# A change to a kernel

A Trainium2 kernel in raw Bass. Each change is traced through the code before it is run; then its result is given, and at the end why.

## The inputs

From the reference program:

~~~python
kernel_name = 'mk_adaln_ffn_d4_seqx_r4_1634b2'
~~~

The reference program's inputs, by name, type and shape:

~~~text
x: float32 [2, 1024, 256]
cond_8: float32 [2, 8]
L0_cond_W_up: float32 [8, 512, 256]
L0_cond_b_up: float32 [8, 512]
L0_cond_W_gate: float32 [8, 512, 256]
L0_cond_b_gate: float32 [8, 512]
L0_cond_W_down: float32 [8, 256, 512]
L0_cond_b_down: float32 [8, 256]
L0_ffn_w_q: float32 [2048, 256]
L0_ffn_keys: float32 [8, 64, 2, 128]
L0_ffn_expert_down: float32 [4096, 256]
L0_ffn_expert_up: float32 [4096, 256]
L0_ffn_norm_w: float32 [256]
L1_cond_W_base: float32 [256, 256]
L1_cond_b_base: float32 [256]
L1_cond_As: float32 [8, 16, 256]
L1_cond_Bs: float32 [8, 256, 16]
L1_ffn_base_W: float32 [256, 256]
L1_ffn_base_b: float32 [256]
L1_ffn_shared_A: float32 [16, 256]
L1_ffn_shared_B: float32 [256, 16]
L1_ffn_routed_A: float32 [6, 16, 256]
L1_ffn_routed_B: float32 [6, 256, 16]
L1_ffn_router_W: float32 [6, 256]
L1_ffn_router_b: float32 [6]
L2_cond_skill_gate: float32 [8, 256, 1024]
L2_cond_skill_up: float32 [8, 256, 1024]
L2_cond_skill_down: float32 [8, 1024, 256]
L2_cond_shared_gate: float32 [256, 1024]
L2_cond_shared_up: float32 [256, 1024]
L2_cond_shared_down: float32 [1024, 256]
L2_ffn_w_gate: float32 [768, 256]
L2_ffn_w_up: float32 [768, 256]
L2_ffn_w_down: float32 [256, 768]
L3_cond_weight: float32 [8, 256, 256]
L3_cond_mask: float32 [256, 256]
L3_cond_bias: float32 [256]
L3_ffn_in_proj_w: float32 [768, 256]
L3_ffn_in_proj_b: float32 [768]
L3_ffn_out_proj_w: float32 [256, 256]
L3_ffn_out_proj_b: float32 [256]
L3_ffn_ln1_g: float32 [256]
L3_ffn_ln1_b: float32 [256]
L3_ffn_ln2_g: float32 [256]
L3_ffn_ln2_b: float32 [256]
L3_ffn_wg: float32 [256, 8]
L3_ffn_w1: float32 [8, 256, 1024]
L3_ffn_b1: float32 [8, 1024]
L3_ffn_w2: float32 [8, 1024, 256]
L3_ffn_b2: float32 [8, 256]
~~~

## The kernel

This version passes the check below. Parts that the changes do not touch are left out, as marked.

~~~python
from contextlib import ExitStack
import concourse.bass as bass
from concourse import mybir
F32 = mybir.dt.float32
U32 = mybir.dt.uint32
ALU = mybir.AluOpType
ACT = mybir.ActivationFunctionType
AX_X = mybir.AxisListType.X
P = 128
B, S, D = 2, 1024, 256
T = B * S
C = D // P
BLK = 512
NBLK = T // BLK
BPB = S // BLK
# ... lines 16 to 18 left out
HEADS, DK, TOPK, NKEYS = 8, 128, 8, 64
NEXP = NKEYS * NKEYS
NG = 2 * HEADS
SLOTS = HEADS * TOPK
TPB = BLK // P
NJ = NEXP // P
# ... lines 25 to 40 left out
class Steps:
    def __init__(self, sem, base=0):
        self.sem, self.base, self.n = sem, base, 0
    def did(self, instruction):
        instruction.then_inc(self.sem, 1)
        self.n += 1
    def settle(self, engine):
        engine.wait_ge(self.sem, self.base + self.n)
class Stage:
    def __init__(self, nc, name):
        self.nc, self.name, self.ctx = nc, name, ExitStack()
    def __enter__(self):
        self.ctx.__enter__()
        return self
    def __exit__(self, *e):
        return self.ctx.__exit__(*e)
    def sb(self, name, shape, dt=F32):
        return self.ctx.enter_context(self.nc.sbuf_tensor(f"{self.name}_{name}", shape, dt))
    def ps(self, name, shape):
        return self.ctx.enter_context(self.nc.psum_tensor(f"{self.name}_{name}", shape, F32))
    def sem(self, name):
        return self.ctx.enter_context(self.nc.semaphore(f"{self.name}_{name}"))
    def block(self):
        return self.ctx.enter_context(self.nc.Block())
def setup(nc, a, g):
    with Stage(nc, "setup") as st:
        sb, sem = st.sb, st.sem
# ... lines 68 to 79 left out
        ps_pair = st.ps("ps_pair", [P, 2 * B])
        loads = sem("loads")
        ident_step = sem("ident_step")
        consts = sem("consts")
# ... lines 84 to 92 left out
        @block.gpsimd
        def _(pool):
            pool.memset(g.ident[:], 0.0).then_inc(ident_step, 1)
            pool.wait_ge(ident_step, 1)
            pool.affine_select(out=g.ident[:], in_=g.ident[:], compare_op=ALU.not_equal, fill=1.0, base=0,
                               pattern=[[-1, P]], channel_multiplier=1).then_inc(ident_step, 1)
            for t, v in ((g.mean_w[:], 1.0 / D), (g.eps[:, 0:1], 1e-6), (g.eps[:, 1:2], 1e-5)):
                pool.memset(t, v).then_inc(consts, 1)
# ... lines 101 to 110 stand in the diff
            s.did(dve.memset(ones_row[:], 1.0))
            dve.wait_ge(loads, 32)
            for b in range(B):
                e = slice(8 * b, 8 * b + 8)
                s.did(dve.max(top[:, e], cond_row[:, e]))
            s.settle(dve)
            for b in range(B):
                e = slice(8 * b, 8 * b + 8)
# ... lines 119 to 125 left out
            for b in range(B):
                e = slice(8 * b, 8 * b + 8)
                s.did(dve.tensor_scalar(prob[:, e], ex[:, e], two[:, b:b + 1], None, ALU.mult))
            s.settle(dve)
            for b in range(B):
                e = slice(8 * b, 8 * b + 8)
                s.did(dve.max(ptop[:, e], prob[:, e]))
            s.settle(dve)
            for b in range(B):
                e = slice(8 * b, 8 * b + 8)
                s.did(dve.max_index(g.pair_idx[:, e], ptop[:, e], prob[:, e]))
                s.did(dve.tensor_tensor(total[:, b:b + 1], ptop[:, 8 * b:8 * b + 1], ptop[:, 8 * b + 1:8 * b + 2], ALU.add))
# ... lines 138 to 141 left out
            for b in range(B):
                s.did(dve.tensor_scalar(wpair[:, 2 * b:2 * b + 2], ptop[:, 8 * b:8 * b + 2], two[:, b:b + 1], None, ALU.mult))
            s.settle(dve)
            s.did(dve.tensor_scalar(wlarge[:], wpair[:], 1.0 - 1.0 / 12, None, ALU.mult))
            s.settle(dve)
            dve.scalar_tensor_tensor(out=wpair[:], in0=wpair[:], scalar=1.0 / 12, in1=wlarge[:],
                                     op0=ALU.mult, op1=ALU.add).then_inc(pair_ready, 1)
# ... lines 149 to 152 left out
        def _(act):
            act.wait_ge(d, 7)
            for b in range(B):
                e = slice(8 * b, 8 * b + 8)
# ... lines 157 to 161 left out
def keys_fold(nc, a, g):
    with Stage(nc, "fold") as st:
        ps = st.ps("ps", [P, C, NG * NKEYS])
# ... lines 165 to 167 left out
        def _(pe):
            for c in range(C):
                for q in range(NG):
                    mm = pe.matmul(ps[:, c, q * NKEYS:(q + 1) * NKEYS], g.wq[:, q, c * P:(c + 1) * P], g.keys[:, q, :],
# ... lines 172 to 174 left out
        def _(dve):
            for c in range(C):
                dve.wait_ge(folded, c + 1)
                dve.tensor_copy(g.key_map[:, c, :], ps[:, c, :]).then_inc(copied, 1)
            dve.wait_ge(copied, C)
def swiglu(nc, a, g):
    with Stage(nc, "swiglu") as st:
        sb, ps, sem = st.sb, st.ps, st.sem
# ... lines 183 to 201 left out
        wload, nload, xload, ahead = sem("wload"), sem("nload"), sem("xload"), sem("ahead")
# ... lines 203 to 207 left out
        def _(sp):
            sp.dma_start(norm_w[:], a["norm_w"]).then_inc(nload, 16)
            sp.dma_start(x[:], a["x"]).then_inc(xload, 16)
            for b in range(B):
# ... lines 212 to 214 left out
                sp.dma_start(w[:], a["cond0"][bass.ds(e, 1), :, :].rearrange("a p n -> p (a n)")).then_inc(wload, 16)
# ... lines 216 to 220 left out
        def _(pe):
            pe.sem_inc(down_ready, 1)
            pe.wait_ge(xload, 16)
            with pe.Fori(0, B) as b:
                pe.wait_ge(wload, b * 16 + 16)
                for k in range(BPB):
                    q = b * BPB + k
                    for m in range(M0):
                        for weight, bank, free, ready in ((w_up, ps_u, su_done, up_ready), (w_gate, ps_g, hid_done, gate_ready)):
                            pe.wait_ge(free, q * M0 + m + 1)
                            for c in range(C):
                                mm = pe.matmul(bank[m % 2][:], weight[:, c, m * P:(m + 1) * P], x[:, c, bass.ds(q * BLK, BLK)],
# ... lines 233 to 247 left out
        def _(act):
            act.sem_inc(su_done, 2)
            act.sem_inc(ms_done, 1)
            act.sem_inc(xc_done, 1)
            with act.Fori(0, B) as b:
# ... lines 253 to 268 left out
        def _(dve):
            dve.sem_inc(hid_done, 2)
            dve.sem_inc(xn_done, 1)
            dve.wait_ge(nload, 16)
            with dve.Fori(0, B) as b:
                dve.wait_ge(wload, b * 16 + 16)
                for k in range(BPB):
                    q = b * BPB + k
                    dve.wait_ge(down_ready, q * C + 1)
                    for m in range(M0):
                        dve.wait_ge(su_done, q * M0 + m + 3)
                        dve.wait_ge(gate_ready, q * M0 + m + 1)
                        dve.scalar_tensor_tensor(out=hid[:, m, :], in0=ps_g[m % 2][:], scalar=b_gate[:, m:m + 1], in1=su[:, m, :],
                                                 op0=ALU.add, op1=ALU.mult).then_inc(hid_done, 1)
                    dve.wait_ge(ms_done, q + 2)
                    dve.reciprocal(rms[:], ms[:]).then_inc(rms_done, 1)
                    dve.wait_ge(rms_done, q + 1)
                    for c in range(C):
                        dve.scalar_tensor_tensor(out=g.x[:, c, bass.ds(q * BLK, BLK)], in0=xc[:, c, :], scalar=norm_w[:, c:c + 1],
                                                 in1=rms[:], op0=ALU.mult, op1=ALU.mult).then_inc(xn_done, 1)
            dve.wait_ge(xn_done, NBLK * C + 1)
# ... lines 290 to 308 stand in the diff
        i8 = sb("i8", [P, NG, 8], U32)
        i8f = sb("i8f", [P, NG, 8])
        sums = sb("sums", [P, HEADS, 8, 8])
        f8 = sb("f8", [P, SLOTS])
# ... lines 313 to 347 stand in the diff
                n = i * PT + t
                if t == 0:
                    pe.wait_ge(xt_done, i + 1)
                pe.wait_ge(sim_read, n)
                for h in range(2):
                    for c in range(C):
                        mm = pe.matmul(ps_s[:, h, :], xt[:, c, t * P:(t + 1) * P],
                                       g.key_map[:, c, h * BLK:(h + 1) * BLK], start=(c == 0), stop=(c == C - 1))
                mm.then_inc(sim_ready, 1)
            def turn(i, t):
                n = i * PT + t
                pe.wait_ge(codes_done, n + 1)
                pe.wait_ge(kept, n * 6)
                flat = codes[:].rearrange("p a k -> p (a k)")
                pe.transpose(ps_t[:, 0:P], flat[:, 0:P], g.ident[:])
                pe.transpose(ps_t[0:SLOTS, P:2 * P], flat[:, P:P + SLOTS], g.ident[:]).then_inc(turned, 1)
            def act_rows(i, group):
                n = i * NGRP + group
                pe.wait_ge(gelu_done, n)
                for r in range(2):
                    j = 2 * group + r
                    for c in range(C):
                        mm = pe.matmul(ps_h[group % 2][:, r, :], down[:, c, j * P:(j + 1) * P],
                                       g.x[:, c, bass.ds(i * PB, PB)], start=(c == 0), stop=(c == C - 1))
                mm.then_inc(h_ready, 1)
            def weigh(i, c):
# ... lines 374 to 385 stand in the diff
                    weigh(i, c)
# ... lines 387 to 397 stand in the diff
                pe.wait_ge(x_done, i)
                for c in range(C):
                    for j in range(NJ):
                        mm = pe.matmul(ps_o[:, c, :], up[:, j, c * P:(c + 1) * P], hg[half][:, j, :],
                                       start=(j == 0), stop=(j == NJ - 1))
                        if c == 0 and j == NJ // 2 and first:
                            turn(i + 1, 1)
                        if c == 0 and j == NJ // 2 and route:
                            scores(i + 2, 1)
                        if c == 1 and j == 2 and route:
                            turn(i + 2, 0)
                mm.then_inc(o_ready, 1)
            scores(0, 0)
            for group in range(NGRP):
                act_rows(0, group)
                if group == 3:
                    scores(0, 1)
                if group == 5:
                    turn(0, 0)
            turn(0, 1)
            work(0, 0, first=True)
            with pe.Fori(0, NPB // 2 - 2) as r:
                work(r * 2 + 1, 1)
                work(r * 2 + 2, 0)
            work(NPB - 3, 1)
            work(NPB - 2, 0, route=False)
            work(NPB - 1, 1, more=False, route=False)
        @block.scalar
        def _(act):
            def stage_x(i):
                act.activation(xt[:], g.x[:, :, bass.ds(i * PB, PB)], ACT.Copy).then_inc(xt_done, 1)
            def gelu(i, half, group):
                act.wait_ge(h_ready, i * NGRP + group + 1)
                act.activation(hg[half][:, 2 * group:2 * group + 2, :], ps_h[group % 2][:], ACT.Gelu).then_inc(gelu_done, 1)
            def keep(i, half, t):
                act.wait_ge(turned, i * PT + t + 1)
                for z in range(2):
                    r, f, col = slice(64 * z, 64 * z + 64), 64 * z, slice(64 * t, 64 * t + 64)
                    act.activation(slots[half][r, 0, col], ps_t[0:64, f:f + 64], ACT.Copy).then_inc(kept, 1)
                    act.activation(slots[half][r, 1, col], ps_t[64:128, f:f + 64], ACT.Copy).then_inc(kept, 1)
                    act.activation(slots[half][r, 2, col], ps_t[0:64, P + f:P + f + 64], ACT.Copy).then_inc(kept, 1)
            def slots_free(i):
                act.wait_ge(a_done, (i - 1) * CHUNKS)
                act.wait_ge(b_done, (i - 1) * CHUNKS)
            def ahead(i, half, route=True):
                slots_free(i)
                keep(i, half, 0)
                act.wait_ge(o_ready, i - 1)
                for group in range(NGRP):
# ... lines 447 to 453 stand in the diff
            stage_x(0)
            for group in range(NGRP):
                gelu(0, 0, group)
                if group == 5:
                    keep(0, 0, 0)
            keep(0, 0, 1)
            act.wait_ge(sim_ready, PT)
# ... lines 461 to 469 stand in the diff
            with act.Fori(0, NPB // 2 - 2) as r:
                ahead(r * 2 + 2, 0)
                ahead(r * 2 + 3, 1)
            ahead(NPB - 2, 0)
            ahead(NPB - 1, 1, route=False)
        @block.gpsimd
        def _(pool):
# ... lines 477 to 483 stand in the diff
                    for c in range(CHUNKS):
                        weights((r * 2 + half) * CHUNKS + c, c, half)
        @block.vector
        def _(dve):
            def pick(i, t):
                n = i * PT + t
                s = Steps(vstep, n * per_tile)
                groups = [ps_s[:, j // 8, (j % 8) * NKEYS:(j % 8 + 1) * NKEYS] for j in range(NG)]
                pair = s8[:].rearrange("p (h two) k -> p h two k", two=2)
                cand = sums[:].rearrange("p h a b -> p h (a b)")
                dve.wait_ge(sim_ready, n + 1)
                dve.sem_inc(seen, 1)
                for j in range(NG // 2):
                    s.did(dve.max(s8[:, j, :], groups[j]))
                yield
                for j in range(NG // 2, NG):
                    s.did(dve.max(s8[:, j, :], groups[j]))
                yield
                s.settle(dve)
                dve.sem_inc(seen, 1)
                for j in range(NG // 2):
                    dve.max_index(i8[:, j, :], s8[:, j, :], groups[j])
                yield
                for j in range(NG // 2, NG - 1):
                    dve.max_index(i8[:, j, :], s8[:, j, :], groups[j])
                dve.max_index(i8[:, NG - 1, :], s8[:, NG - 1, :], groups[NG - 1]).then_inc(sim_read, 1)
                s.did(dve.tensor_tensor(sums[:], pair[:, :, 0, :].unsqueeze(3).to_broadcast([P, HEADS, 8, 8]),
                                        pair[:, :, 1, :].unsqueeze(2).to_broadcast([P, HEADS, 8, 8]), ALU.add))
                yield
                s.settle(dve)
                dve.sem_inc(seen, 1)
                for h in range(HEADS):
# ... lines 516 to 518 left out
                dve.sem_inc(seen, 1)
                for h in range(HEADS):
                    s.did(dve.max_index(p8[:, h * 8:h * 8 + 8], f8[:, h * 8:h * 8 + 8], cand[:, h, :]))
                s.settle(dve)
                s.did(dve.tensor_copy(i8f[:], i8[:]))
                s.did(dve.tensor_scalar(rank[:, 0, :], p8[:], 3, None, ALU.logical_shift_right))
                s.did(dve.tensor_scalar(rank[:, 1, :], p8[:], 7, None, ALU.bitwise_and))
                s.settle(dve)
                s.did(dve.tensor_copy(rankf[:], rank[:]))
                yield
# ... lines 529 to 541 stand in the diff
                s.did(dve.tensor_copy(ju[:], ij[:, 1, :]))
                s.settle(dve)
                s.did(dve.tensor_scalar(jb[:, 0, :], ju[:], 1, None, ALU.bitwise_and))
                s.did(dve.tensor_scalar(jb[:, 1, :], ju[:], 1, None, ALU.logical_shift_right))
                s.settle(dve)
                s.did(dve.tensor_copy(jf[:], jb[:]))
                s.settle(dve)
                dve.wait_ge(turned, n)
                s.did(dve.tensor_copy(codes[:, 1, :], jf[:, 1, :]))
                s.did(dve.tensor_scalar(codes[:, 2, :], f8[:], 0.0, None, ALU.max))
                dve.scalar_tensor_tensor(out=codes[:, 0, :], in0=jf[:, 0, :], scalar=64.0, in1=ij[:, 0, :],
                                         op0=ALU.mult, op1=ALU.add).then_inc(codes_done, 1)
                dve.wait_ge(codes_done, n + 1)
                assert s.n == per_tile, s.n
                yield
            def build(i, c, half):
# ... lines 558 to 572 stand in the diff
                    if not (last and at >= CHUNKS):
# ... lines 574 to 584 stand in the diff
                    t0 = c // CPT * P + c % CPT * PAIRS
# ... lines 586 to 592 stand in the diff
                            pass
            dve.sem_inc(p_done, 1)
            for t in range(PT):
                for _ in pick(0, t):
# ... lines 597 to 610 stand in the diff
        sb, ps, sem = st.sb, st.ps, st.sem
        a_rows = sb("a_rows", [P, D])
        b_rows = sb("b_rows", [P, D])
        w_rep = sb("w_rep", [P, B])
        b_scaled = [sb(f"b_scaled{b}", [P, D]) for b in range(B)]
        w_base = sb("w_base", [P, C, D])
        w_eff = [sb(f"w_eff{b}", [P, C, D]) for b in range(B)]
        cols = sb("cols", [P, 2 * C])
# ... lines 619 to 638 left out
        ps_a = ps("ps_a", [P, C, BLK])
        ps_l = ps("ps_l", [P, T // P, 8])
        ps_h = ps("ps_h", [P, BLK])
        ps_o = [ps(f"ps_o{i}", [P, C, BLK]) for i in range(2)]
# ... lines 643 to 646 left out
        wide_done, w_ready, hw_done, o_ready, x_done = sem("wide_done"), sem("w_ready"), sem("hw_done"), sem("o_ready"), sem("x_done")
# ... lines 648 to 653 left out
        blocks = [slice(q * BLK, (q + 1) * BLK) for q in range(NBLK)]
        @block.sync
        def _(sp):
# ... lines 657 to 660 left out
            sp.dma_start(g.skill[:], a["skills"][bass.ds(e, 1), :, :].rearrange("a p n -> p (a n)")).then_inc(ahead, 16)
# ... lines 662 to 669 left out
        def _(pe):
# ... lines 671 to 698 left out
            def base(q):
                if q >= 2:
                    pe.wait_ge(x_done, (q - 1) * C)
# ... lines 702 to 705 left out
            def spread(q):
# ... lines 707 to 710 left out
                mm.then_inc(w_ready, 1)
# ... lines 712 to 726 left out
            for q in range(NBLK):
# ... lines 728 to 732 left out
                mm.then_inc(o_ready, 1)
# ... lines 734 to 751 left out
        def _(dve):
# ... lines 753 to 759 left out
            for b in range(B):
                dve.tensor_scalar(b_scaled[b][:], b_rows[:], w_rep[:, b:b + 1], 2.0, ALU.mult, ALU.mult).then_inc(scaled, 1)
            for b in range(B):
                dve.wait_ge(fold_ready, b + 1)
                dve.tensor_tensor(w_eff[b][:], ps_a[:, :, 0:D], w_base[:], ALU.add).then_inc(w_done, 1)
# ... lines 765 to 783 left out
            dve.tensor_copy(wide[:, :, 0:E1 * R1].rearrange("p t (e r) -> p t e r", r=R1),
                            sparse[:].unsqueeze(3).to_broadcast([P, tiles, E1, R1])).then_inc(wide_done, 1)
            def weighted(q):
                dve.wait_ge(w_ready, q + 1)
                dve.wait_ge(hs_done, q + 1)
                if q >= 2:
                    dve.wait_ge(o_ready, q - 1)
                dve.tensor_tensor(hw[q % 2][:], ps_h[0:R1ALL, :], hs[:, blocks[q]], ALU.mult).then_inc(hw_done, 1)
            weighted(0)
            for q in range(NBLK):
                if q + 1 < NBLK:
                    weighted(q + 1)
                dve.wait_ge(o_ready, q + 1)
                for m in range(C):
                    xs = g.x[:, m, blocks[q]]
                    dve.scalar_tensor_tensor(out=xs, in0=ps_o[q % 2][:, m, :], scalar=cols[:, C + m:C + m + 1], in1=xs,
                                             op0=ALU.add, op1=ALU.add).then_inc(x_done, 1)
            dve.wait_ge(x_done, NBLK * C)
NQW = C * Q2
NQB = 3 * NQW // QB
class FourBits:
# ... lines 805 to 807 left out
    def scales(self, dve):
        dve.tensor_reduce(self.peak[:], self.w[:], AX_X, ALU.max, apply_absolute_value=True).then_inc(self.scaled, 1)
        dve.wait_ge(self.scaled, 1)
        dve.tensor_scalar(self.scale[:], self.peak[:], 1.0 / 7, 1e-12, ALU.mult, ALU.max).then_inc(self.scaled, 1)
        dve.wait_ge(self.scaled, 2)
        dve.reciprocal(self.inv[:], self.scale[:]).then_inc(self.scaled, 1)
    def rounded(self, pool):
# ... lines 815 to 817 left out
        pool.tensor_tensor(w, w, self.inv[:].unsqueeze(2).to_broadcast(wide), ALU.mult).then_inc(self.step, 1)
        pool.wait_ge(self.step, 1)
        pool.tensor_scalar(w, w, ROUND, ROUND, ALU.add, ALU.subtract).then_inc(self.step, 1)
# ... lines 821 to 823 left out
        pool.tensor_tensor(w, w, self.scale[:].unsqueeze(2).to_broadcast(wide), ALU.mult).then_inc(self.step, 1)
        pool.wait_ge(self.step, 4)
def skills(nc, a, g):
    with Stage(nc, "skills") as st:
        sb, ps, sem = st.sb, st.ps, st.sem
# ... lines 829 to 846 left out
        def _(sp):
            sp.sem_inc(wload[0], 16)
            for b in range(B):
                for s in range(2):
# ... lines 851 to 854 left out
                    sp.dma_start(w[s][:], a["skills"][bass.ds(e, 1), :, :].rearrange("a p n -> p (a n)")).then_inc(wload[s], 16)
# ... lines 856 to 860 left out
        def _(pe):
            pe.sem_inc(d_ready, 1)
# ... lines 863 to 888 left out
        def _(act):
            act.sem_inc(gelu_done, 2)
            act.sem_inc(y_done, 1)
            with act.Fori(0, B) as b:
# ... lines 893 to 898 left out
                for k in range(BPB):
                    for c in range(C):
                        act.activation(g.y[:, c, bass.ds((b * BPB + k) * BLK, BLK)], acc[k][c][:], ACT.Copy).then_inc(y_done, 1)
            act.wait_ge(y_done, NBLK * C + 1)
        @block.vector
        def _(dve):
            dve.sem_inc(hid_done, 2)
            four.scales(dve)
            with dve.Fori(0, B) as b:
                for j, (s, k, m) in enumerate(plan):
# ... lines 909 to 916 left out
                    dve.scalar_tensor_tensor(out=hid[j % 4][:], in0=ps_u[j % 2][:], scalar=scale, in1=act_g[j % 2][:],
                                             op0=ALU.mult, op1=ALU.mult).then_inc(hid_done, 1)
def weights4(nc, a, g):
    with Stage(nc, "weights4") as st:
        ps, sem = st.ps, st.sem
# ... lines 922 to 945 left out
def quant_ffn(nc, a, g):
    with Stage(nc, "quant") as st:
        sb, ps, sem = st.sb, st.ps, st.sem
# ... lines 949 to 964 left out
        sig_done, sigq_done, x_done, d_ready = sem("sig_done"), sem("sigq_done"), sem("x_done"), sem("d_ready")
# ... lines 966 to 995 left out
        def _(dve):
# ... lines 997 to 1013 left out
            for m in range(MQ):
# ... lines 1015 to 1020 left out
                dve.tensor_tensor(gate[:, m, :], gate[:, m, :], u, ALU.mult).then_inc(sigq_done, 1)
# ... lines 1022 to 1036 left out
            for q in range(NBLK):
                for c in range(C):
                    dve.wait_ge(d_ready, q * C + c + 1)
                    xs = g.x[:, c, q * BLK:(q + 1) * BLK]
                    dve.tensor_tensor(xs, ps_m[(q * C + c) % 8][:], xs, ALU.add).then_inc(x_done, 1)
            dve.wait_ge(x_done, NBLK * C)
        @block.gpsimd
        def _(pool):
# ... lines 1045 to 1059 left out
            for n in range(5):
                pool.wait_ge(vstep, marks["top", n])
                pool.partition_all_reduce(alltop[:, n:n + 1], top[:, n:n + 1], P, bass.bass_isa.ReduceOp.max).then_inc(spread, 1)
# ... lines 1063 to 1120 left out
def attend(nc, a, g):
    with Stage(nc, "attend") as st:
        sb, ps, sem = st.sb, st.ps, st.sem
# ... lines 1124 to 1139 left out
        first = [(b, k, m) for k in range(BPB) for b in range(B) for m in range(C)]
# ... lines 1141 to 1163 left out
        def _(pe):
# ... lines 1165 to 1173 left out
            def part(r, kind, source):
                for m in range(C):
                    n = kept(r, kind, m)
                    col = (C + m) * P if kind == 0 else (2 * C + m) * P
# ... lines 1178 to 1252 left out
        def _(dve):
# ... lines 1254 to 1258 left out
            def multiply(r):
                for j, (m, l) in enumerate(pairs):
# ... lines 1261 to 1266 left out
                    dve.scalar_tensor_tensor(out=prod[n % 4][:], in0=ps_q[n % 2][:], scalar=b_in[:, m:m + 1],
                                             in1=dk[:, m, r * BLK:(r + 1) * BLK], op0=ALU.add, op1=ALU.mult).then_inc(prod_done, 1)
            def mix(r):
                for j, (m, l) in enumerate(pairs):
# ... lines 1271 to 1273 left out
                    dve.tensor_tensor(share[n % 4][:], share[n % 4][:], dv[:, m, r * BLK:(r + 1) * BLK], ALU.mult).then_inc(mix_done, 1)
                    dve.wait_ge(mix_done, n + 1)
                    dve.tensor_tensor(g.o[:, m, l * S + r * BLK:l * S + (r + 1) * BLK], share[n % 4][:],
                                      v1[:, m, r * BLK:(r + 1) * BLK], ALU.add).then_inc(o_done, 1)
# ... lines 1278 to 1284 left out
def experts(nc, a, g):
    with Stage(nc, "experts") as st:
        sb, ps, sem = st.sb, st.ps, st.sem
# ... lines 1288 to 1291 left out
        ps_w = [ps(f"ps_w{i}", [P, C, D]) for i in range(2)]
# ... lines 1293 to 1322 left out
        def _(dve):
# ... lines 1324 to 1327 left out
            for e in range(E3):
                if e >= WRING:
                    dve.wait_ge(loads[e % WRING], 32 * (e // WRING))
                for f in range(n_f):
                    bias = b1[:, f * E3 + e:f * E3 + e + 1]
                    if f == 0:
                        dve.tensor_scalar(part[:, e, :], w2[e % WRING][:, f, :], bias, None, ALU.mult).then_inc(b_step, 1)
                    else:
                        dve.wait_ge(b_step, e * n_f + f)
                        dve.scalar_tensor_tensor(out=part[:, e, :], in0=w2[e % WRING][:, f, :], scalar=bias, in1=part[:, e, :],
                                                 op0=ALU.mult, op1=ALU.add).then_inc(b_step, 1)
                dve.wait_ge(folded, e + 1)
                dve.tensor_copy(g.w12[:, :, e, :], ps_w[e % 2][:]).then_inc(kept, 1)
            dve.wait_ge(summed, 1)
            dve.tensor_tensor(g.c12[:], ps_c[0:E3, :], b2[:], ALU.add).then_inc(kept, 1)
# ... lines 1343 to 1345 left out
def tail(nc, a, g, out):
    with Stage(nc, "tail") as st:
        sb, ps, sem = st.sb, st.ps, st.sem
# ... lines 1349 to 1362 left out
        before = sb("before", [P, NT + 1, E3])
# ... lines 1364 to 1378 left out
        ps_o = free[2][:].rearrange("p (c n) -> p c n", c=C)
        ps_h = free[3]
        bank = [ps_n[0], ps_n[1], ps_t[0], ps_t[1]]
        presets, vstep, astep, y_done, x_done = sem("presets"), sem("vstep"), sem("astep"), sem("y_done"), sem("x_done")
# ... lines 1383 to 1389 left out
        sd2_done, o_ready, o_done = sem("sd2_done"), sem("o_ready"), sem("o_done")
# ... lines 1391 to 1396 left out
        def _(pool):
# ... lines 1398 to 1400 left out
            pool.affine_select(out=upto[:], in_=upto[:], compare_op=ALU.is_ge, fill=0.0, base=0,
                               pattern=[[1, P]], channel_multiplier=-1).then_inc(presets, 1)
            pool.wait_ge(presets, 3)
            pool.wait_ge(spread_done, 1)
            for p in range(NPAIR):
                y = y1t[:, 2 * p:2 * p + 2, :]
                pool.wait_ge(n_done, p + 1)
                pool.tensor_tensor(y, nrm[p % 2][:], affine[:, 0, :].unsqueeze(1).to_broadcast([P, 2, D]), ALU.mult).then_inc(y1t_step, 1)
                pool.wait_ge(y1t_step, 2 * p + 1)
                pool.tensor_tensor(y, y, affine[:, 1, :].unsqueeze(1).to_broadcast([P, 2, D]), ALU.add).then_inc(y1t_step, 1)
            pool.wait_ge(y1t_step, 2 * NPAIR)
        @block.vector
        def _(dve):
# ... lines 1414 to 1451 left out
            def count(p):
# ... lines 1453 to 1455 left out
                of = slice(2 * p, 2 * p + 2)
# ... lines 1457 to 1485 left out
            def finish(t):
                dve.wait_ge(sd2_done, t + 1)
                then(dve.reciprocal(sd[:, 1, t:t + 1], sd[:, 1, t:t + 1]))
                if t >= 2:
                    dve.wait_ge(o_ready, t - 1)
                s.did(normalize(1, t, n2[t % 2][:], acc[t % 2][:]))
                marks["n2", t] = s.n
            def give(p):
                dve.wait_ge(o_ready, 2 * p + 2)
                if p >= 2:
                    dve.wait_ge(stored[p % 2], 16 * (p // 2))
                dve.wait_ge(x_done, (p // 2 + 1) * C)
                for c in range(C):
                    dve.scalar_tensor_tensor(out=o[p % 2][:, c, :], in0=ps_o[:, c, :], scalar=g.cols2[:, c:c + 1],
                                             in1=g.x[:, c, tokens(2 * p, pair)], op0=ALU.mult, op1=ALU.add).then_inc(o_done, 1)
            for k in range(2):
                for c in range(C):
                    col = (k + 1) * C + c
# ... lines 1504 to 1531 left out
        def _(pe):
# ... lines 1533 to 1543 left out
            def turn(p):
                pe.wait_ge(n_done, p + 1)
                if p >= 2:
                    pe.wait_ge(y1f_done, (p - 1) * C)
                for c in range(C):
                    for i in range(2):
                        mm = pe.transpose(ps_t[p % 2][:, c, i * P:(i + 1) * P], nrm[p % 2][:, i, c * P:(c + 1) * P], g.ident[:])
                mm.then_inc(t_ready, 1)
# ... lines 1552 to 1584 left out
            def give(t):
# ... lines 1586 to 1590 left out
                mm.then_inc(o_ready, 1)
# ... lines 1592 to 1623 left out
        def _(act):
# ... lines 1625 to 1628 left out
            def outcome(q):
                for c in range(C):
                    x = g.x[:, c, q * BLK:(q + 1) * BLK]
                    act.activation(x, x, ACT.Identity, bias=g.cols2[:, C + c:C + c + 1]).then_inc(x_done, 1)
            def deviation(p):
                act.wait_ge(vstep, marks["stats", 0, p])
                act.activation(sd[:, 0, 2 * p:2 * p + 2].unsqueeze(2), mv[:, 0, 2 * p:2 * p + 2, 1:2], ACT.Sqrt,
# ... lines 1636 to 1678 left out
def program(nc, a, out):
    g = Held()
    with ExitStack() as ctx:
        g.x = ctx.enter_context(nc.sbuf_tensor("all_x", [P, C, T], F32))
        g.cond_all = ctx.enter_context(nc.sbuf_tensor("all_cond_all", [P, B * E8], F32))
        g.best = ctx.enter_context(nc.sbuf_tensor("all_best", [1, B * 8], U32))
        g.pair_idx = ctx.enter_context(nc.sbuf_tensor("all_pair_idx", [1, B * 8], U32))
        g.pair_w = ctx.enter_context(nc.sbuf_tensor("all_pair_w", [P, 2 * B], F32))
        g.ident = ctx.enter_context(nc.sbuf_tensor("all_ident", [P, P], F32))
# ... lines 1688 to 1694 stand in the diff
            g.down = layer.enter_context(nc.sbuf_tensor("layer0_down", [P, C, NEXP], F32))
            g.up = layer.enter_context(nc.sbuf_tensor("layer0_up", [P, NJ, D], F32))
            with ExitStack() as routing:
                g.wq = routing.enter_context(nc.sbuf_tensor("layer0_wq", [P, NG, D], F32))
                g.keys = routing.enter_context(nc.sbuf_tensor("layer0_keys", [P, NG, NKEYS], F32))
                swiglu(nc, a, g)
                keys_fold(nc, a, g)
            peer(nc, a, g)
        g.y = ctx.enter_context(nc.sbuf_tensor("layers_y", [P, C, T], F32))
        g.b_bot = ctx.enter_context(nc.sbuf_tensor("layer3_b_bot", [P, C], F32))
        g.o = ctx.enter_context(nc.sbuf_tensor("layer3_o", [P, C, T], F32))
        g.wb = ctx.enter_context(nc.sbuf_tensor("layer3_wb", [P, B, C * D], F32))
        g.w_in = ctx.enter_context(nc.sbuf_tensor("layer3_w_in", [P, C, 3 * D], F32))
        g.b_in = ctx.enter_context(nc.sbuf_tensor("layer3_b_in", [P, NQKV], F32))
        with ExitStack() as layer:
            g.qw = layer.enter_context(nc.sbuf_tensor("layer2_qw", [P, 3 * NQW], F32))
            with ExitStack() as four:
                g.q4 = four.enter_context(nc.sbuf_tensor("layer2_q4", [P, NQB, QB], F32))
                g.skill = four.enter_context(nc.sbuf_tensor("layer2_skill", [P, SKILL], F32))
# ... lines 1714 to 1717 left out
        g.w12 = ctx.enter_context(nc.sbuf_tensor("layer3_w12", [P, C, E3, D], F32))
        g.c12 = ctx.enter_context(nc.sbuf_tensor("layer3_c12", [E3, D], F32))
        g.w_out = ctx.enter_context(nc.sbuf_tensor("layer3_w_out", [P, C, D], F32))
        g.wg = ctx.enter_context(nc.sbuf_tensor("layer3_wg", [P, C, E3], F32))
        g.cols = ctx.enter_context(nc.sbuf_tensor("layer3_cols", [P, 3 * C], F32))
        g.cols2 = ctx.enter_context(nc.sbuf_tensor("layer3_cols2", [P, 2 * C], F32))
        with ExitStack() as folds:
            g.b1 = folds.enter_context(nc.sbuf_tensor("layer3_b1", [P, FF // P * E3], F32))
            g.b2 = folds.enter_context(nc.sbuf_tensor("layer3_b2", [E3, D], F32))
            g.w1 = [folds.enter_context(nc.sbuf_tensor(f"layer3_w1_{i}", [P, FF // P, D], F32)) for i in range(WRING)]
            g.w2 = [folds.enter_context(nc.sbuf_tensor(f"layer3_w2_{i}", [P, FF // P, D], F32)) for i in range(WRING)]
# ... lines 1729 to 1735 left out
def lay_out(np, z):
    def turn(name):
        return z[name].swapaxes(-1, -2)
# ... lines 1739 to 1742 left out
    return {
        "x": rows(z["x"].reshape(T, D).T),
        "cond": z["cond_8"],
        "cond0": np.concatenate(
            [flat(rows(turn("L0_cond_W_" + k)), 2) for k in ("up", "gate", "down")]
# ... lines 1748 to 1756 left out
        "l1_wbase": rows(turn("L1_cond_W_base")),
        "l1_cols": np.concatenate([columns(z["L1_cond_b_base"]), columns(z["L1_ffn_base_b"])], axis=-1),
        "l1_basew": rows(turn("L1_ffn_base_W")),
        "l1_ra": rows(np.concatenate([z["L1_ffn_routed_A"].reshape(E1 * R1, D), z["L1_ffn_shared_A"]]).T),
        "l1_rb": np.concatenate([z["L1_ffn_routed_B"].transpose(0, 2, 1).reshape(E1 * R1, D), turn("L1_ffn_shared_B")]),
        "l1_rw": rows(turn("L1_ffn_router_W")),
# ... lines 1763 to 1766 left out
        "l3_w": rows(turn("L3_cond_weight")).swapaxes(0, 1).reshape(P, E3, C * D),
        "l3_mask": flat(rows(turn("L3_cond_mask")), 1),
        "l3_win": rows(turn("L3_ffn_in_proj_w")),
# ... lines 1770 to 1792 left out
~~~

## The check

Each version is built for the chip and then run in the instruction-level simulator with its race detector on. The run must end, and the outputs must be finite and agree with the reference within bounds. A version can fail by a data race, a semaphore race, a deadlock, NaN or inf, wrong values, a read of memory that it has not written, or a refusal by the build. The simulator fills memory that was never written with NaN and refuses most reads of bytes that still belong to an earlier tile. The race detector takes semaphore waits and drains, with what follows from them, as order. Queue order serves between TensorE's matmuls and transposes, except in the row-tile case below; on another engine it does not order a compute instruction's write after an earlier compute instruction's read, whatever the distance. It also counts as data races, when nothing orders them, two engines on one PSUM bank and 32-partition quadrant, reads included; two matmuls from different row tiles of one tiling mode into one bank and quadrant; and two Pool instructions in which different Q7 cores both read or both write the same 16 partitions, the cores being counted from each operand's start partition. A wait on an engine's compute instruction covers its earlier compute instructions. Most reads of SBUF or PSUM bytes last written under another tensor's name are refused, padding included.

## Change 1, to the kernel above

~~~diff
--- before.py
+++ after.py
@@ -101,10 +101,6 @@
             pool.iota(g.iota_a[:], pattern=[[1, P]], base=0, channel_multiplier=0,
                       allow_small_or_imprecise_dtypes=True).then_inc(consts, 1)
             pool.wait_ge(consts, 4)
-            for half in range(2):
-                pool.iota(g.iota_b[64 * half:64 * half + 64, :], pattern=[[1, 64]], base=-32 * half,
-                          channel_multiplier=0, allow_small_or_imprecise_dtypes=True).then_inc(consts, 1)
-                pool.wait_ge(consts, 5 + half)
         @block.vector
         def _(dve):
             s = Steps(d)
@@ -290,19 +286,22 @@
 PB = 256
 NPB = T // PB
 PT = PB // P
-PAIRS = 8
+PAIRS = 16
+WJ = NJ
+WC = 32
 CHUNKS = PB // 2 // PAIRS
 CPT = CHUNKS // PT
 RING = 4
 NGRP = NJ // 2
+GPC = NGRP // CHUNKS
 def peer(nc, a, g):
     with Stage(nc, "peer") as st:
         sb, ps, sem = st.sb, st.ps, st.sem
         down, up = g.down, g.up
         hg = [sb(f"hg{i}", [P, NJ, PB]) for i in range(2)]
         am = [sb(f"am{i}", [P, PAIRS, P]) for i in range(RING)]
-        bm = [sb(f"bm{i}", [P, PAIRS, 64]) for i in range(RING)]
-        xin = [sb(f"xin{i}", [P, C, PB]) for i in range(2)]
+        bm = [sb(f"bm{i}", [P, PAIRS, WJ]) for i in range(RING)]
+        xin = sb("xin", [P, C, PB])
         xt = sb("xt", [P, C, PB])
         slots = [sb(f"slots{i}", [P, 3, PB // 2]) for i in range(2)]
         s8 = sb("s8", [P, NG, 8])
@@ -313,35 +312,33 @@
         p8 = sb("p8", [P, SLOTS], U32)
         rank = sb("rank", [P, 2, SLOTS], U32)
         rankf = sb("rankf", [P, 2, SLOTS])
-        oneh = sb("oneh", [P, SLOTS, 8])
-        ij = sb("ij", [P, 2, SLOTS])
+        oneh = sums[:].rearrange("p h a b -> p (h a) b")
+        ij = s8[:].rearrange("p (z g) k -> p z (g k)", z=2)
         ju = sb("ju", [P, SLOTS], U32)
         jb = sb("jb", [P, 2, SLOTS], U32)
         jf = sb("jf", [P, 2, SLOTS])
         codes = sb("codes", [P, 3, SLOTS])
         ps_h = [ps(f"ps_h{i}", [P, 2, PB]) for i in range(2)]
-        ps_w = [ps(f"ps_w{i}", [P, PAIRS, 64]) for i in range(2)]
+        ps_w = ps("ps_w", [P, 2, PAIRS, WJ])
         ps_o = ps("ps_o", [P, C, PB])
         ps_s = ps("ps_s", [P, 2, BLK])
         ps_t = ps("ps_t", [P, BLK])
-        xload = [sem(f"xload{i}") for i in range(2)]
+        xload = sem("xload")
         xt_done, sim_ready, sim_read, vstep, seen = sem("xt_done"), sem("sim_ready"), sem("sim_read"), sem("vstep"), sem("seen")
         codes_done, turned, kept = sem("codes_done"), sem("turned"), sem("kept")
         h_ready, gelu_done = sem("h_ready"), sem("gelu_done")
         a_done, beq_done, b_done = sem("a_done"), sem("beq_done"), sem("b_done")
-        w_ready, p_done, o_ready, x_done = sem("w_ready"), sem("p_done"), sem("o_ready"), sem("x_done")
+        w_begun, w_ready, p_done, o_ready, x_done = sem("w_begun"), sem("w_ready"), sem("p_done"), sem("o_ready"), sem("x_done")
         block = st.block()
         per_tile = NG + 1 + 2 * HEADS + 3 + 1 + 2 * 3 + 1 + 2 + 1 + 2
         @block.sync
         def _(sp):
-            def load_x(i, k):
-                sp.dma_start(xin[k][:], a["x"][:, :, bass.ds(i * PB, PB)]).then_inc(xload[k], 16)
-            for k in range(2):
-                load_x(k, k)
-            with sp.Fori(1, NPB // 2) as r:
-                for k in range(2):
-                    sp.wait_ge(x_done, r * 2 + k - 1)
-                    load_x(r * 2 + k, k)
+            def load_x(i):
+                sp.dma_start(xin[:], a["x"][:, :, bass.ds(i * PB, PB)]).then_inc(xload, 16)
+            load_x(0)
+            with sp.Fori(1, NPB) as r:
+                sp.wait_ge(x_done, r)
+                load_x(r)
         @block.tensor
         def _(pe):
             def scores(i, t):
@@ -374,12 +371,15 @@
                 n = i * CHUNKS + c
                 pe.wait_ge(a_done, n + 1)
                 pe.wait_ge(b_done, n + 1)
-                pe.wait_ge(p_done, n)
+                pe.wait_ge(p_done, n + 1)
+                pe.sem_inc(w_begun, 1)
                 for m in range(PAIRS):
-                    for z in range(2):
-                        half = slice(64 * z, 64 * z + 64)
-                        mm = pe.matmul(ps_w[c % 2][half, m, :], am[c % RING][:, m, half], bm[c % RING][:, m, :],
-                                       start=True, stop=True)
+                    for k in range(P // WC):
+                        of = slice(WC * k, WC * k + WC)
+                        for z in range(2):
+                            token = slice(64 * z, 64 * z + 64)
+                            mm = pe.matmul(ps_w[of, z, m, :], am[c % RING][token, m, of], bm[c % RING][token, m, :],
+                                           start=True, stop=True)
                 mm.then_inc(w_ready, 1)
             def work(i, half, first=False, more=True, route=True):
                 for c in range(CHUNKS):
@@ -387,11 +387,12 @@
                     if more:
                         if first and c % CPT == 0:
                             scores(i + 1, c // CPT)
-                        act_rows(i + 1, c)
-                        if first and c == CPT + 1:
-                            turn(i + 1, 0)
-                        if not first and c == 2:
-                            turn(i + 1, 1)
+                        for group in range(c * GPC, (c + 1) * GPC):
+                            act_rows(i + 1, group)
+                            if first and group == NGRP // 2 + 1:
+                                turn(i + 1, 0)
+                            if not first and group == 2:
+                                turn(i + 1, 1)
                 if route:
                     scores(i + 2, 0)
                 pe.wait_ge(p_done, i * CHUNKS + CHUNKS + 1)
@@ -447,7 +448,7 @@
                     gelu(i, half, group)
                     if group == 3:
                         keep(i, half, 1)
-                    if group == CPT and route:
+                    if group == NGRP // 2 and route:
                         act.wait_ge(sim_ready, (i + 1) * PT)
                         stage_x(i + 1)
             act.sem_inc(gelu_done, 1)
@@ -461,9 +462,9 @@
             stage_x(1)
             for group in range(NGRP):
                 gelu(1, 1, group)
-                if group == CPT + 1:
+                if group == NGRP // 2 + 1:
                     keep(1, 1, 0)
-                if group == CPT + 3:
+                if group == NGRP // 2 + 3:
                     act.wait_ge(sim_ready, 2 * PT)
                     stage_x(2)
             keep(1, 1, 1)
@@ -477,7 +478,7 @@
             def weights(n, c, half):
                 pool.wait_ge(beq_done, n + 1)
                 pool.tensor_tensor(bm[c % RING][:], bm[c % RING][:],
-                                   slots[half][:, 2, c * PAIRS:(c + 1) * PAIRS].unsqueeze(2).to_broadcast([P, PAIRS, 64]),
+                                   slots[half][:, 2, c * PAIRS:(c + 1) * PAIRS].unsqueeze(2).to_broadcast([P, PAIRS, WJ]),
                                    ALU.mult).then_inc(b_done, 1)
             with pool.Fori(0, NPB // 2) as r:
                 for half in range(2):
@@ -529,13 +530,13 @@
                 ids = i8f[:].rearrange("p (h two) k -> p h two k", two=2)
                 for z in range(2):
                     s.settle(dve)
-                    s.did(dve.tensor_tensor(oneh[:], rankf[:, z, :].unsqueeze(2).to_broadcast([P, SLOTS, 8]),
+                    s.did(dve.tensor_tensor(oneh, rankf[:, z, :].unsqueeze(2).to_broadcast([P, SLOTS, 8]),
                                             g.iota_a[:, 0:8].unsqueeze(1).to_broadcast([P, SLOTS, 8]), ALU.is_equal))
                     s.settle(dve)
-                    o = oneh[:].rearrange("p (h k) a -> p h k a", h=HEADS)
+                    o = oneh.rearrange("p (h k) a -> p h k a", h=HEADS)
                     s.did(dve.tensor_tensor(o, o, ids[:, :, z, :].unsqueeze(2).to_broadcast([P, HEADS, 8, 8]), ALU.mult))
                     s.settle(dve)
-                    s.did(dve.tensor_reduce(ij[:, z, :], oneh[:], AX_X, ALU.add))
+                    s.did(dve.tensor_reduce(ij[:, z, :], oneh, AX_X, ALU.add))
                     if z == 0:
                         yield
                 s.settle(dve)
@@ -558,15 +559,15 @@
                 if c % CPT == 0:
                     dve.wait_ge(kept, (i * PT + c // CPT + 1) * 6)
                 col = slice(c * PAIRS, (c + 1) * PAIRS)
-                dve.tensor_tensor(bm[c % RING][:], g.iota_b[:].unsqueeze(1).to_broadcast([P, PAIRS, 64]),
-                                  slots[half][:, 1, col].unsqueeze(2).to_broadcast([P, PAIRS, 64]), ALU.is_equal).then_inc(beq_done, 1)
+                dve.tensor_tensor(bm[c % RING][:], g.iota_a[:, 0:WJ].unsqueeze(1).to_broadcast([P, PAIRS, WJ]),
+                                  slots[half][:, 1, col].unsqueeze(2).to_broadcast([P, PAIRS, WJ]), ALU.is_equal).then_inc(beq_done, 1)
                 dve.tensor_tensor(am[c % RING][:], g.iota_a[:].unsqueeze(1).to_broadcast([P, PAIRS, P]),
                                   slots[half][:, 0, col].unsqueeze(2).to_broadcast([P, PAIRS, P]), ALU.is_equal).then_inc(a_done, 1)
-            def add_out(i, half, n_load):
-                dve.wait_ge(xload[half], n_load * 16 + 16)
+            def add_out(i):
+                dve.wait_ge(xload, i * 16 + 16)
                 dve.wait_ge(o_ready, i + 1)
-                dve.tensor_tensor(g.x[:, :, bass.ds(i * PB, PB)], ps_o[:], xin[half][:], ALU.add).then_inc(x_done, 1)
-            def work(i, half, r, first=False, last=False, route=True):
+                dve.tensor_tensor(g.x[:, :, bass.ds(i * PB, PB)], ps_o[:], xin[:], ALU.add).then_inc(x_done, 1)
+            def work(i, half, first=False, last=False, route=True):
                 for c in range(CHUNKS):
                     n = i * CHUNKS + c
                     at = c + RING - 1
@@ -574,11 +575,12 @@
                         dve.wait_ge(w_ready, n)
                         build(i + at // CHUNKS, at % CHUNKS, (half + at // CHUNKS) % 2)
                     if c == 0 and not first:
-                        add_out(i - 1, 1 - half, r)
+                        add_out(i - 1)
                     if first:
                         if c % CPT == 0:
                             parts = pick(i + 1, c // CPT)
-                        next(parts)
+                        for _ in range(GPC):
+                            next(parts)
                     if c == 0:
                         dve.wait_ge(gelu_done, i * NGRP + NGRP + 1)
                     dve.wait_ge(w_ready, n + 1)
@@ -586,7 +588,7 @@
                     h = hg[half][:].rearrange("p j (z m) -> p z j m", z=PT * 2)
                     z0, m0 = 2 * (c // CPT), c % CPT * PAIRS
                     acts = h[:, z0:z0 + 2, :, m0:m0 + PAIRS]
-                    dve.tensor_tensor(acts, ps_w[c % 2][:].rearrange("p m (z j) -> p z j m", z=2), acts, ALU.mult).then_inc(p_done, 1)
+                    dve.tensor_tensor(acts, ps_w[:].rearrange("p z m j -> p z j m"), acts, ALU.mult).then_inc(p_done, 1)
                 if route:
                     for t in range(PT):
                         for _ in pick(i + 2, t):
@@ -597,14 +599,14 @@
                     pass
             for c in range(RING - 1):
                 build(0, c, 0)
-            work(0, 0, 0, first=True)
+            work(0, 0, first=True)
             with dve.Fori(0, NPB // 2 - 2) as r:
-                work(r * 2 + 1, 1, r)
-                work(r * 2 + 2, 0, r)
-            work(NPB - 3, 1, NPB // 2 - 2)
-            work(NPB - 2, 0, NPB // 2 - 2, route=False)
-            work(NPB - 1, 1, NPB // 2 - 1, last=True, route=False)
-            add_out(NPB - 1, 1, NPB // 2 - 1)
+                work(r * 2 + 1, 1)
+                work(r * 2 + 2, 0)
+            work(NPB - 3, 1)
+            work(NPB - 2, 0, route=False)
+            work(NPB - 1, 1, last=True, route=False)
+            add_out(NPB - 1)
             dve.wait_ge(x_done, NPB)
 def lora(nc, a, g):
     with Stage(nc, "lora") as st:
@@ -1688,7 +1690,6 @@
         g.mean_w = ctx.enter_context(nc.sbuf_tensor("all_mean_w", [P, P], F32))
         g.eps = ctx.enter_context(nc.sbuf_tensor("all_eps", [P, 2], F32))
         g.iota_a = ctx.enter_context(nc.sbuf_tensor("all_iota_a", [P, P], F32))
-        g.iota_b = ctx.enter_context(nc.sbuf_tensor("all_iota_b", [P, 64], F32))
         setup(nc, a, g)
         with ExitStack() as layer:
             g.key_map = layer.enter_context(nc.sbuf_tensor("layer0_key_map", [P, C, NG * NKEYS], F32))
~~~

### Trace

1. The hunks in order.
 - `setup`: the two `pool.iota` writes of `g.iota_b` go, with their `consts` increments and waits 5 and 6.
 - Constants: `PAIRS` 8 to 16, `WJ` = 32, `WC` = 32. So `CHUNKS` = 128/16 = 8, `CPT` = 4, `GPC` = 16/8 = 2, while `NPB` = 8, `PT` = 2 and `NGRP` = 16 stay.
 - Buffers: `am` doubles, `bm` becomes [P,16,32], `xin` is single, `oneh` is a view of `sums`, `ij` a view of `s8`. `ps_w` becomes one [P,2,16,32] tensor. `xload` is one semaphore and `w_begun` is new.
 - `sp`: one load per block, gated by `x_done`.
 - `weigh`: 64-row by 32-column matmuls, with a `p_done` wait of n + 1. PE `work`: two `act_rows` per chunk.
 - ACT: the group constants are respelled. Pool: the broadcast width is `WJ`.
 - DVE: views in `pick`, `iota_a` in `build`, new `add_out`, two `next(parts)` per chunk, new `ps_w` read.
 - `program`: the `all_iota_b` tensor is gone.

2. `consts`: three memsets and one iota give 4, so `pool.wait_ge(consts, 4)` is met. The printed waits on 5 and 6 leave with their increments. Any wait in the left-out setup lines is not visible. `build`, the printed reader of `iota_b`, now reads `iota_a[:, 0:32]`, written in `setup` as 0..31.

3. Does the single-token product keep the meaning? `keep` puts token half z's slots on partitions 64z..64z+63. Code 0 is (j&1)*64 + i, in 0..127, and code 1 is j>>1, in 0..31. The old `iota_b` shifted partitions 64..127 by -32, so its 64 columns were (z, j). The new matmul contracts only partitions `token` and writes `ps_w[of, z, m, :]`: same rows, same (z, j), same sum over 64 slots. The four `of` slices cover 128 rows.

4. Banks: `ps_h` 2, `ps_w` 2*16*32*4 = 4096 B = 2, `ps_o` 1, `ps_s` 2, `ps_t` 1, in all 8. Each allocation is a whole number of banks. For fixed z the region is 16*32*4 = 2048 B, exactly one bank. Do row tiles 0 and 64 meet in one bank and quadrant? z = 0 reads partitions 0..63 and writes the first bank; z = 1 reads 64..127 and writes the second. They never meet.

5. Operands: stationary and moving both start at partition 0 or 64, K = 64, M = 32, N = 32, output at 0, 32, 64 or 96. The Trainium skill's tensor page puts row and column tile positions at those multiples of 32 and matches them to start partitions, so these positions are legal. Each matmul has `start=True` and is a complete sum, so cleared bits in a bank and quadrant cost nothing. The increment sits on the last matmul only (k = 3, z = 1). That tensor page states that matmuls complete in program order even when tiles overlap, and that one increment on the last is sound.

6. `ps_w` reuse: DVE first does `sem_inc(p_done, 1)`. `weigh(0,0)` waits 1. `weigh(0,1)` waits 2, meaning chunk 0 multiplied. Chunk 63 waits 64, meaning 63 multiplies. With one buffer this is the needed count, and it also keeps PE off banks that DVE is reading. `w_begun` has no printed wait and blocks nothing.

7. Does the tighter wait make a cycle in `work(0, first)`? Trip c = 0: DVE builds chunk 3, then `pick(1,0)` needs `sim_ready` 3. PE gives it in `scores(1,0)` right after `weigh(0,0)`, before `weigh(0,1)`. DVE then needs `gelu_done` 17 (1 + 16) and `w_ready` 1, both independent of the later PE wait. No cycle at c = 0.

8. The printed `pick` yields are: two in the maxima, one in the indices, one after `sums`, one after `rankf`, one at z = 0 and one at the end. That is seven, while the passing code takes 8 nexts per tile, so the eighth must be among the three left-out lines. Four chunks times `GPC` 2 is again 8. `codes_done` 3 arrives at DVE c = 3.

9. Trip c = 4: PE runs `weigh(0,4)` (`p_done` 5), `scores(1,1)`, groups 8 and 9, then `turn(1,0)`, which needs `codes_done` 3, already given. ACT keeps after group 9. DVE c = 5 calls `build(1,0)`, which waits `kept` 18; that comes from this keep without further DVE work. At c = 7 `pick(1,1)` waits `turned` 3, given at c = 4. ACT at group 11 waits `sim_ready` 4, given at c = 4. All close.

10. Middle trip, i = 1: `act_rows(2,2)` is at c = 1 and followed by `turn(2,1)`, with `codes_done` 6 from the picks ending the previous work. It needs `kept` 30 from `ahead(2)`, whose `slots_free` asks `a_done` and `b_done` 8, exactly block 0's builds. ACT group 8 waits `sim_ready` 6 before restaging `xt`. Last block: no `act_rows`, builds stop at `at >= 8`, and 64 builds match Pool's 4*2*8.

11. Ring: chunk n + 3 reuses the slot of n - 1, guarded by `wait_ge(w_ready, n)`. 8 is a multiple of `RING`, so slots stay aligned across blocks. `am` and `bm` reads by PE and Pool's in-place product precede that count through `b_done`.

12. `oneh` over `sums`: the last reads of `cand` are `max_index` into `p8`, followed by `s.settle(dve)` before any `oneh` write. The next tile's write of `sums` follows settles over `tensor_reduce`. The shape is 8*8 rows of 8, contiguous.

13. `ij` over `s8`: the untracked `max_index` reads of `s8` precede the tracked `sums` add, whose settle covers them. The last `ij` read increments `codes_done`, and `dve.wait_ge(codes_done, n + 1)` stands before the next tile's `max` into `s8`. 2*8*8 splits as 2 by 64. Both views keep the tensor's own name.

14. `xin`: load r waits `x_done` r, that is `add_out(r-1)` complete. `add_out(i)` waits `xload` 16(i+1); only one load is in flight, so no partial counts mix. r runs 1..7, giving 128 at the end. `add_out(7)` waits that.

15. The multiply: `acts` is [P,2,32,16] with m0 up to 48, and `ps_w` as z j m has the same shape. It has one PSUM input and three free dims, as earlier.

16. Space, per partition in bytes. Held: `x` 16384, `ident` 512, `mean_w` 512, `iota_a` 512, `best` 64, `pair_idx` 64, `pair_w` 16, `eps` 8, `cond_all` 64 if `E8` is 8; 18136. Layer: 8192 + 32768 + 32768, running 91864.
 Peer: `hg` 65536, `am` 32768, `bm` 8192, `xin` 2048, `xt` 2048, `slots` 3072, `s8`, `i8`, `i8f` 1536, `sums` 2048, `f8`, `p8` 512, `rank`, `rankf` 1024, `ju` 256, `jb`, `jf` 1024, `codes` 768; 120832.
 Total 212696. The Trainium skill's SBUF page leaves 224 - 16, about 208 KiB, or about 212,800 B. The margin is only about 100 B, with `eps` and `pair_w` rounded to 32 B. It fits, narrowly, and rests on the unseen `E8` and on no further reserve.

17. Weighing: no race, cycle or wrong index was found. The riskiest new access is the row-tiled write of `ps_w`, closed by z choosing the bank and by `pe.wait_ge(p_done, n + 1)`. The remaining doubt is a build refusal over the margin of about 100 B. The forecast is a pass.

Verdict before the run: it passes the check (chance of passing: 77 in 100).

### Result

The version passed the check. It also gave the right result on a Trainium2 chip.

## Why change 1 passed

A near version failed with a data race:

~~~text
RaceCondition: Single-core race (core 0)
WRITE(peer_bm0) without proper synchronization with prior op WRITE(peer_bm0) which is Pool instruction #18, but this WRITE is only synchronized with Pool instructions through #17.
Prior Instruction I-8553 :  PL TensorTensor wait:S[peer_beq_done]>=R[Pool_tmp_8550] out=[dt.float32@peer_bm0_set:[[512, 128], [1, 512]]] in=[dt.float32@peer_bm0_set:[[512, 128], [1, 512]], dt.float32@peer_slots0_set+352:[[384, 128], [1, 16], [0, 32]]] op=AluOpType.mult  update:S[peer_b_done]++1
[cut]
~~~

From that version to this one (the hunks that bear on the fault; 8 others are left out):

~~~diff
--- before.py
+++ after.py
@@ -292,5 +292,5 @@
 CHUNKS = PB // 2 // PAIRS
 CPT = CHUNKS // PT
-RING = 3
+RING = 4
 NGRP = NJ // 2
 GPC = NGRP // CHUNKS
~~~

The easiest place to break is the reuse of `am` and `bm` slots across blocks. `build` picks its slot by `c % RING`, with `c` restarting each block, yet the guard `dve.wait_ge(w_ready, n)` covers only the matmuls of chunks 0 to n-1. That is enough only if `CHUNKS` is a multiple of `RING`. Here `CHUNKS` is 8 and `RING = 4`: chunk n+3 always reuses the slot of chunk n-1.

In the near version `RING` was 3. At c = 6, `at` is 8, so the first chunk of the next block goes to slot 0, which chunk 6 holds. The wait for `w_ready` 6 covers chunks 0 to 5 only. The message agrees. Pool's product on `peer_bm0` reads `peer_slots0_set+352`, and 352 = 2*128 + 96, so c = 96/16 = 6. The second write is synchronized only through Pool #17, one before #18. That it is the `is_equal` write of `build` is likely, since its instruction is cut.

The rule comes from the code's own indexing and from the message. The other differences are not printed here. In change 1 the single `xin` and the views `oneh` and `ij` free 4608 B. Without them four slots would total 217304 B against about 212,800 by the traced sum (not run).

The trace in hindsight. The forecast was right. Step 11 decided it: chunk n + 3 reuses the slot of n - 1, and 8 is a multiple of `RING`. It gave the real reason, though step 17 named the `ps_w` write as the riskiest access instead.

The sum of 212696 B recounts correctly. Step 8 inferred its eighth `yield` from left-out lines, and step 16 guessed `E8` as 8. The pass settles that the build accepts the space, that the row-tiled `ps_w` writes raise no conflict in the check, and that the single-buffer `p_done` wait makes no cycle. The separate chip run gave the right result.

To carry over. When a change alters the chunk count or the ring depth and slots are chosen by a chunk index that restarts each block, check that the count is a multiple of the depth. Otherwise trace the first reuse across the block boundary against its wait.
